# A change to a kernel

A Trainium2 kernel in Tile for eight cores. Each change is traced through the code before it is run; then its result is given, and at the end why.

## The inputs

From the reference program:

~~~python
kernel_name = 'mk_adj_resnorm_d2_adj_64_8d294f'
def setup_float32(seed: int = 0):
    np.random.seed(seed)
    _w = jnp.asarray
    def _rec_inputs():
        import jax
        import jax.numpy as jnp
        _gk = jax.random.key(0)
        x = -0.006082 + 1.001 * jax.random.normal(jax.random.fold_in(_gk, 1), (128, 128, 64), jnp.float32)
        _a = jax.random.bernoulli(jax.random.fold_in(_gk, 2), 0.03125, (128, 128, 128))
        _a = jnp.logical_or(_a, jnp.swapaxes(_a, -1, -2))
        _a = jnp.logical_or(_a, jnp.eye(128, dtype=bool))
        _af = _a.astype(jnp.float32)
        _af = _af * jax.random.uniform(jax.random.fold_in(_gk, 3), (128, 128, 128), jnp.float32, 0.05, 4.42607)
        adj = _af
        return x, adj
    x, adj = _rec_inputs()
    def _L0_gnn_setup():
        import jax, jax.numpy as jnp
        import numpy as np
        key = jax.random.key(0)
        ks = jax.random.split(key, 6)
        B, N, F, H, O = (2, 512, 64, 192, 64)
        x = jax.random.normal(ks[0], (B, N, F), dtype=jnp.float32)
        adj = jax.random.normal(ks[1], (B, N, N), dtype=jnp.float32)
        W1 = jax.random.normal(ks[2], (2 * F, H), dtype=jnp.float32) * (1.0 / np.sqrt(2 * F))
        b1 = jax.random.normal(ks[3], (H,), dtype=jnp.float32) * 0.02
        W2 = jax.random.normal(ks[4], (H, O), dtype=jnp.float32) * (1.0 / np.sqrt(H))
        b2 = jax.random.normal(ks[5], (O,), dtype=jnp.float32) * 0.02
        return {'x': x, 'adj': adj, 'W1': W1, 'b1': b1, 'W2': W2, 'b2': b2}
    _L0_gnn_all = _L0_gnn_setup()
    _L0_gnn_in = {k: v for k, v in _L0_gnn_all.items() if k in ('W1', 'b1', 'W2', 'b2', )}
    del _L0_gnn_all
    def _L1_gnn_setup():
        import jax, jax.numpy as jnp
        import numpy as np
        key = jax.random.key(0)
        ks = jax.random.split(key, 8)
        B, N, D, H, O = (4, 4096, 64, 128, 64)
        feat = jax.random.normal(ks[0], (B, N, D), dtype=jnp.float32)
        adj = jax.random.uniform(ks[1], (B, N, N), dtype=jnp.float32)
        def lin(k, fan_in, fan_out):
            k1, k2 = jax.random.split(k)
            bound = 1.0 / np.sqrt(fan_in)
            W = jax.random.uniform(k1, (fan_in, fan_out), minval=-bound, maxval=bound, dtype=jnp.float32)
            b = jax.random.uniform(k2, (fan_out,), minval=-bound, maxval=bound, dtype=jnp.float32)
            return (W, b)
        W1, b1 = lin(ks[2], D, H)
        W2, b2 = lin(ks[3], H, H)
        W3, b3 = lin(ks[4], H, O)
        return {'feat': feat, 'adj': adj, 'W1': W1, 'b1': b1, 'W2': W2, 'b2': b2, 'W3': W3, 'b3': b3}
    _L1_gnn_all = _L1_gnn_setup()
    _L1_gnn_in = {k: v for k, v in _L1_gnn_all.items() if k in ('W1', 'b1', 'W2', 'b2', 'W3', 'b3', )}
    del _L1_gnn_all
    return {
        "x": x,
        "adj": adj,
        "L0_gnn_W1": _L0_gnn_in["W1"],
        "L0_gnn_b1": _L0_gnn_in["b1"],
        "L0_gnn_W2": _L0_gnn_in["W2"],
        "L0_gnn_b2": _L0_gnn_in["b2"],
        "L1_gnn_W1": _L1_gnn_in["W1"],
        "L1_gnn_b1": _L1_gnn_in["b1"],
        "L1_gnn_W2": _L1_gnn_in["W2"],
        "L1_gnn_b2": _L1_gnn_in["b2"],
        "L1_gnn_W3": _L1_gnn_in["W3"],
        "L1_gnn_b3": _L1_gnn_in["b3"],
    }
def setup_inputs():
    return {k: jnp.asarray(v).astype(jnp.bfloat16) for k, v in setup_float32(0).items()}
~~~

## The kernel

This version passes the check below. Parts that the changes do not touch are left out, as marked.

~~~python
import numpy as np
import ml_dtypes
from contextlib import ExitStack
from concourse import mybir
import concourse.bass as bass
from concourse.libnrt import PhysicalAddress, get_dma_mask_from_physical
from concourse.libnrt_rust import logical_to_physical_core_id
BF = mybir.dt.bfloat16
F32 = mybir.dt.float32
I32 = mybir.dt.int32
OP = mybir.AluOpType
ACTF = mybir.ActivationFunctionType
ENG = mybir.EngineType
COMP = [ENG.PE, ENG.Activation, ENG.DVE, ENG.Pool, ENG.SP]
NB = 16
N = 128
F = 64
H = 192
# ... lines 19 to 26 left out
VL = 18
VR = 2
EXT = VL + N + VR
BANKW = [sum(m + l + r for (_, m, _, l, _, r) in blk) for blk in BLOCKS]
BANKO = [0, BANKW[0], BANKW[0] + BANKW[1]]
# ... lines 32 to 35 left out
    for bi, blk in enumerate(BLOCKS):
# ... lines 37 to 59 left out
def kernel(tc, ins, outs):
    nc = tc.nc
    x, adj, out = ins["x"], ins["adj"], outs[0]
    V, S, G = nc.vector, nc.scalar, nc.gpsimd
    class Tensor:
        clock = 0.0
        def matmul(self, out, lhsT, rhs, **kw):
            n = 1
            for d in rhs.shape[1:]:
                n *= d
            self.clock += max(n, 48) / 1.95 * out.shape[0] / N
            nc.tensor.matmul(out, lhsT=lhsT, rhs=rhs, **kw)
    PE = Tensor()
# ... lines 73 to 93 left out
    with ExitStack() as st:
        cp = st.enter_context(tc.sbuf_pool(name="const", bufs=1))
        big = st.enter_context(tc.sbuf_pool(name="big", bufs=1))
        wk = st.enter_context(tc.sbuf_pool(name="wk", bufs=4))
        rp = st.enter_context(tc.sbuf_pool(name="rp", bufs=6))
        zp = st.enter_context(tc.psum_pool(name="zp", bufs=4))
        pp = st.enter_context(tc.psum_pool(name="pp", bufs=3))
# ... lines 101 to 106 stand in the diff
        def load_adjT(b0, nb):
# ... lines 108 to 115 stand in the diff
        b2b = cp.tile([N, F], BF, name="b2b")
        G1z = cp.tile([N, 2, N], BF, name="G1z")
        G2 = cp.tile([N, N], BF, name="G2")
        G3 = cp.tile([N, F], BF, name="G3")
        gb = cp.tile([N, 2], BF, name="gb")
        g3b = cp.tile([N, F], BF, name="g3b")
        w2 = ins["L0_gnn_W2"]
        b1 = ins["L0_gnn_b1"]
        C0 = 2 * N + EXT
        ONE = cp.tile([N, N], BF, name="ONE")[:]
        NEG = cp.tile([N, N], BF, name="NEG")[:]
        warm = cp.tile([N, 1], F32, name="warm")
        V.memset(warm[:], 0.0)
        epsc = cp.tile([N, 1], F32, name="epsc")
        G.memset(epsc[:], EPS)
        V.memset(ONE, 1.0)
# ... lines 132 to 142 stand in the diff
        for h in range(2):
            nc.scalar.dma_start(out=xz[:, 0, h, h, :], in_=xv[h, :, 0, :])
# ... lines 145 to 152 stand in the diff
        G.dma_start(out=b1c[:, 0:1], in_=b1[0:128].rearrange("(p o) -> p o", o=1))
        for h in range(2):
            hs = slice(64 * h, 64 * h + 64)
            G.dma_start(out=b1c[hs, 1:2], in_=b1[128:192].rearrange("(p o) -> p o", o=1))
        for h in range(2):
            G.dma_start(out=xz[:, 1:, h, h, :], in_=xv[h, :, 1:, :])
        G.dma_start(out=b2b[:], in_=ins["L0_gnn_b2"].rearrange("(o f) -> o f", o=1).broadcast_to([N, F]))
        for h in range(2):
            G.dma_start(out=G1z[64 * h:64 * h + 64, h, :], in_=ins["L1_gnn_W1"][:, :])
        G.dma_start(out=G2[:], in_=ins["L1_gnn_W2"][:, :])
        G.dma_start(out=G3[:], in_=ins["L1_gnn_W3"][:, :])
        G.dma_start(out=gb[:, 0:1], in_=ins["L1_gnn_b1"].rearrange("(p o) -> p o", o=1))
        G.dma_start(out=gb[:, 1:2], in_=ins["L1_gnn_b2"].rearrange("(p o) -> p o", o=1))
        G.dma_start(out=g3b[:], in_=ins["L1_gnn_b3"].rearrange("(o f) -> o f", o=1).broadcast_to([N, F]))
        TC, U_ = cbt[:, 0:N], cbt[:, N:2 * N]
        IE = cbt[:, 2 * N:C0]
        SEL, SELB, I_, CEN = [cbt[:, C0 + i * N:C0 + (i + 1) * N] for i in range(4)]
# ... lines 170 to 174 left out
        b1f = cp.tile([N, 2], F32, name="b1f")
        gbf = cp.tile([N, 3], F32, name="gbf")
        cst = cp.tile([N, 6], F32, name="cst")
        ncen = [0]
        def center(dst, src):
            i = ncen[0]
            ncen[0] += 1
            r0 = src.shape[0]
            m = cst[0:r0, i:i + 1] if r0 == N else cst[64 * (i - 1):64 * i, i:i + 1]
            V.tensor_reduce(m, src, mybir.AxisListType.X, OP.add)
            G.tensor_scalar(m, m, -1.0 / F, None, OP.mult)
            G.tensor_tensor(dst, src, m.broadcast_to([r0, F]), OP.add)
        mT = big.tile([N, NB, N], BF, name="mT")
        Pm = big.tile([N, NB, EXT], BF, name="Pm")
        PmT = big.tile([N, NB, N], BF, name="PmT")
# ... lines 190 to 197 stand in the diff
        x1 = big.tile([N, NB, F], BF, name="x1")
        fin = big.tile([N, 4, 256], BF, name="fin")
        def ps():
            return pp.tile([N, 512], F32, name="pst", tag="pp")
# ... lines 202 to 207 stand in the diff
            mask(4, 4)
            yield 0
            mask(8, 4)
            yield 0
            mask(12, 4)
            yield 500
            dg = ps()
# ... lines 215 to 220 stand in the diff
            for p in range(NB // 2):
                PE.matmul(ct[0:2 * NLEV, p:p + 1], lhsT=flat(ind[:, 2 * p:2 * p + 2, :]), rhs=ONE[:, 0:1], start=True, stop=True, skip_group_check=True)
            V.tensor_scalar(over[:], ct[0:2 * NLEV, 0:NB // 2], capc, None, OP.is_gt)
            yield 700
            fl = ps()
            PE.matmul(fl[0:1, 0:NB // 2], lhsT=ONE[0:2 * NLEV, 0:1], rhs=over[:], start=True, stop=True)
            V.tensor_reduce(flag[:], fl[0:1, 0:NB // 2], mybir.AxisListType.X, OP.max)
            yield 0
        def overflow():
            with tc.sbuf_pool(name="ovp", bufs=1) as op_:
                pf = zp.tile([N, 512], F32, name="z")
                PE.matmul(pf[0:1, 0:NB // 2], lhsT=ONE[0:2 * NLEV, 0:1], rhs=over[:], start=True, stop=True)
                pflag = op_.tile([1, NB // 2], I32, name="pflag")
                V.tensor_copy(pflag[:], pf[0:1, 0:NB // 2])
                cntb = op_.tile([N, 1], BF, name="cntb")
                V.tensor_copy(cntb[:], cntc)
                cr = zp.tile([N, 512], F32, name="z")
                PE.matmul(cr[:, 0:N], lhsT=cntb[:].broadcast_to([N, N]), rhs=I_, start=True, stop=True)
                crow = op_.tile([N, N], F32, name="crow")
                V.tensor_copy(crow[:], cr[:, 0:N])
                pf1 = op_.tile([1, 1], I32, name="pf1")
# ... lines 242 to 249 left out
        def overflow_pair(p, crow):
            nm = "o"
            with tc.sbuf_pool(name="ov" + nm, bufs=1) as op_:
                def z():
                    return zp.tile([N, 512], F32, name="z")
# ... lines 255 to 258 left out
                D = z()
# ... lines 260 to 262 left out
                D = z()
                PE.matmul(D[:, 0:2 * N], lhsT=ONE, rhs=flat(mm[:]), start=True, stop=False)
                for h in range(2):
                    PE.matmul(D[:, h * N:(h + 1) * N], lhsT=mm[:, h, :], rhs=NEG, start=False, stop=(h == 1))
                comp = op_.tile([N, 2, N], BF, name="cm" + nm)
                V.tensor_tensor(comp[:], D[:, 0:2 * N].rearrange("p (b j) -> p b j", b=2), TC[:, None, :].broadcast_to([N, 2, N]), OP.is_lt)
# ... lines 269 to 271 left out
                Rn = op_.tile([N, 2, N], BF, name="Rn" + nm)
                S.activation(flat(Rn[:]), rn[:, 0:2 * N], ACTF.Identity, bias=pbig)
                pc = z()
                for h in range(2):
                    PE.matmul(pc[:, h:h + 1], lhsT=comp[:, h, :], rhs=ONE[:, 0:1], start=True, stop=True, skip_group_check=True)
                pos = op_.tile([N, 2], F32, name="ps" + nm)
                V.tensor_copy(pos[:], pc[:, 0:2])
                pm = op_.tile([N, 2, N], BF, name="pm" + nm)
                for h in range(2):
                    V.tensor_scalar(pm[:, h, :], IE[:, VL:VL + N], pos[:, h:h + 1], None, OP.is_equal)
                rk = z()
                for h in range(2):
                    PE.matmul(rk[:, h * N:(h + 1) * N], lhsT=Rn[:, h, :], rhs=pm[:, h, :], start=True, stop=True, skip_group_check=True)
                Rs = op_.tile([N, 2, N], F32, name="Rs" + nm)
# ... lines 286 to 302 stand in the diff
                V.memset(lev[:], float(LEV0 - 1))
                acc = op_.tile([N, N], F32, name="ac" + nm)
                V.memset(acc[:], 0.0)
                sg = op_.tile([N, 2, N], BF, name="sg" + nm)
                r = op_.tile([N, 3, N], BF, name="r" + nm)
                top = load(mx)
                with tc.For_i(LEV0, top + 1):
                    V.tensor_scalar(lev[:], lev[:], 1.0, None, OP.add)
                    V.tensor_scalar(sg[:], Rs[:], lev[:, 0:1], None, OP.is_equal)
# ... lines 312 to 324 stand in the diff
                    PE.matmul(zy[:, 0:N], lhsT=W2B[:], rhs=r[:, 2, :], start=True, stop=False, skip_group_check=True)
                    for h in range(2):
                        PE.matmul(zy[64 * h:64 * h + 64, 0:N], lhsT=W2A[:], rhs=r[:, h, :], start=False, stop=True, skip_group_check=True)
                    V.tensor_tensor(acc[:], acc[:], zy[:, 0:N], OP.add)
                accb = op_.tile([N, N], BF, name="ab" + nm)
                V.tensor_copy(accb[:], acc[:])
                t4 = z()
                PE.matmul(t4[:, 0:N], lhsT=accb[:], rhs=CEN, start=True, stop=True)
                V.tensor_copy(Ex[:, bass.ds(p * 2, 2), :], t4[:, 0:N].rearrange("p (b f) -> p b f", b=2))
        WT = cp.tile([N, 2, N], BF, name="WT")
        def warm_pe(n):
            d = zp.tile([N, 512], F32, name="z")
            for _ in range(n):
                nc.tensor.matmul(d[:, 0:N], lhsT=ONE, rhs=NEG, start=True, stop=True, skip_group_check=True)
        def weights():
# ... lines 340 to 348 stand in the diff
                V.tensor_copy(WA[hs, h, :], w[hs, 0:128])
                V.tensor_copy(WA[hs, 2, hs], w[hs, 128:192])
            yield
            wt = ps()
            PE.matmul(wt[:, 0:N], lhsT=w1t[:, 0:128], rhs=SELB, start=True, stop=True, skip_group_check=True)
            PE.matmul(wt[0:64, N:2 * N], lhsT=w1t[:, 128:192], rhs=SELB, start=False, stop=True, skip_group_check=True)
            S.copy(WT[:, 0, :], wt[:, 0:N])
            S.copy(WT[0:64, 1, :], wt[0:64, N:2 * N])
            yield 700
# ... lines 358 to 370 stand in the diff
            center(cens["W2A"][:], W2A[:])
            for h in range(2):
                hs = slice(64 * h, 64 * h + 64)
                center(cens["W2B"][hs, hs], W2B[hs, hs])
            center(cens["b2b"][:], b2b[:])
            center(cens["G3"][:], G3[:])
            center(cens["g3b"][:], g3b[:])
            G.tensor_copy(gbf[:, 0:2], gb[:])
        def sums():
            sm = ps()
            PE.matmul(sm[:, 0:F], lhsT=ONE, rhs=cens["G3"][:], start=True, stop=True, skip_group_check=True)
            PE.matmul(sm[:, F:F + 1], lhsT=G2[:], rhs=ONE[:, 0:1], start=True, stop=True, skip_group_check=True)
            V.tensor_tensor(cens["g3s"][:], cens["g3b"][:], sm[:, 0:F], OP.subtract)
            V.tensor_tensor(gbf[:, 2:3], gbf[:, 1:2], sm[:, F:F + 1], OP.subtract)
            yield 0
        def sgen(bs, small, banks):
            for (bi, off, d, m, dl, l, dr, r) in ALL:
                if bi not in banks:
                    continue
                o = BANKO[bi] + off
                V.tensor_scalar(Sg[:, bs, o + l:o + l + m], R[:, bs, VL:VL + m], float(d), None, OP.is_equal)
                if l:
                    small.tensor_scalar(Sg[:, bs, o:o + l], R[:, bs, VL - l:VL], float(dl), None, OP.is_equal)
                if r:
                    small.tensor_scalar(Sg[:, bs, o + l + m:o + l + m + r], R[:, bs, VL + N:VL + N + r], float(dr), None, OP.is_equal)
        def prep(b0, nb, small):
            npair = nb // 2
# ... lines 398 to 408 stand in the diff
            Rn = wk.tile([N, 4, N], BF, name="Rn")
            if b0:
                S.activation(flat(Rn[:])[:, 0:nb * N], rn[:, 0:nb * N], ACTF.Identity, bias=pbig)
            else:
                V.tensor_scalar(flat(Rn[:])[:, 0:nb * N], rn[:, 0:nb * N], BIG + 1, None, OP.add)
            yield 1600
# ... lines 415 to 427 stand in the diff
                for b in range(2):
                    PE.matmul(rk[:, b * EXT:(b + 1) * EXT], lhsT=Rn[:, 2 * q + b, :], rhs=Pm[:, b0 + 2 * q + b, :],
                              start=True, stop=True, skip_group_check=True)
                S.copy(flat(R[:, b0 + 2 * q:b0 + 2 * q + 2, :]), rk[:, 0:2 * EXT])
                yield 700
            sgen(bs, small, (0,))
            yield 700
            sgen(bs, small, (1,))
            yield 700
# ... lines 437 to 448 stand in the diff
                    PE.matmul(t2[:, q * EXT:(q + 1) * EXT], lhsT=xz[:, p0 + q, h, :, :].rearrange("p c f -> p (c f)"),
                              rhs=Pm[:, b0 + 2 * q + h, :], start=(h == 0), stop=(h == 1), skip_group_check=True)
            S.copy(flat(xsT[:, p0:p0 + npair, :]), t2[:, 0:npair * EXT])
# ... lines 452 to 460 stand in the diff
                S.activation(flat(AT[:, p0 + q, 0:2, :]), t4[:, 0:2 * N], ACTF.Identity, bias=b1f[:, 0:1])
                S.activation(AT[:, p0 + q, 2, :], t4[:, 2 * N:3 * N], ACTF.Identity, bias=b1f[:, 1:2])
                yield 600
            gen = corr(b0, nb, degc)
            for q in range(npair):
                corrs[p0 + q] = gen
            side.add(gen)
        corrs = {}
        def corr(b0, nb, degc):
            npair = nb // 2
            p0 = b0 // 2
            bs = slice(b0, b0 + nb)
            yield 300
            atr = wk.tile([N, 2, 3, N], BF, name="atr")
            V.tensor_scalar(atr[:, 0:npair].rearrange("p a b c -> p (a b c)"), AT[:, p0:p0 + npair].rearrange("p a b c -> p (a b c)"), 0.0, None, OP.max)
            pt = ps()
            for b in range(nb):
                PE.matmul(pt[:, b * N:(b + 1) * N], lhsT=Pm[:, b0 + b, VL:VL + N], rhs=I_, start=True, stop=True, skip_group_check=True)
            S.copy(flat(PmT[:, bs, :]), pt[:, 0:nb * N])
            yield 1600
            t5 = ps()
            for b in range(nb):
                PE.matmul(t5[:, 4 * F + b:4 * F + b + 1], lhsT=Pm[:, b0 + b, VL:VL + N], rhs=degc[:, b:b + 1], start=True, stop=True, skip_group_check=True)
            for q in range(npair):
                PE.matmul(t5[:, q * N:(q + 1) * N], lhsT=atr[:, q, 2, :], rhs=cens["W2B"][:], start=True, stop=False, skip_group_check=True)
                for h in range(2):
                    PE.matmul(t5[:, q * N + h * F:q * N + h * F + F], lhsT=atr[:, q, h, :], rhs=cens["W2A"][:], start=False, stop=True, skip_group_check=True)
            ws = wk.tile([N, 4], F32, name="ws")
# ... lines 489 to 495 stand in the diff
            cs = slice(BANKO[bi], BANKO[bi] + w)
            if bi == 0:
                V.scalar_tensor_tensor(r[:, cs].rearrange("p (l s) -> p l s", l=NMAX), z[:, 0:w].rearrange("p (l s) -> p l s", l=NMAX), -1.0,
                                       AT[:, p, u, None, :].broadcast_to([N, NMAX, N]), OP.mult, OP.max)
            else:
                S.activation(r[:, cs], z[:, 0:w], ACTF.Relu, bias=b1f[:, (u // 2):(u // 2) + 1])
        def aadd(z, u, bi, p):
            if bi:
                for (bb, off, d, m, dl, l, dr, rr) in ALL:
                    if bb == bi:
                        PE.matmul(z[:, off:off + l + m + rr], lhsT=WA[:, u, :], rhs=xsT[:, p, VL - l:VL + m + rr], start=False, stop=True, skip_group_check=True)
        def main_a(p, u):
            if u not in rstore.setdefault(p, {}):
                rstore[p][u] = rp.tile([N, E], BF, name="r")
# ... lines 510 to 516 stand in the diff
        def main_b(p, between=lambda: None):
            r = rstore.setdefault(p, {})[2] = rp.tile([N, E], BF, name="r")
            zs = []
            for bi in range(3):
# ... lines 521 to 527 stand in the diff
            yield
            for bi in range(1, 3):
                aadd(zs[bi], 2, bi, p)
                evac(2, bi, r, zs[bi], p)
                yield
        ystore = {}
        def w2b(p):
            Y = yp.tile([N, 512], F32, name="Y")
            ystore[p] = Y
            rs = rstore[p]
            for i, (bi, off, d, m, dl, l, dr, rr) in enumerate(ALL):
                o = BANKO[bi] + off
                PE.matmul(Y[:, VL - l:VL + m + rr], lhsT=W2B[:], rhs=rs[2][:, o:o + l + m + rr], start=(i == 0), stop=False, skip_group_check=True)
                if i == 6:
                    yield
            yield
        def w2a(p):
            a = 2 * p
# ... lines 546 to 557 stand in the diff
            if tail[0] and turn[0] % 2:
                return zp.tile([N, 512], F32, name="z")
            return ps()
        def epi(p):
# ... lines 562 to 580 stand in the diff
                PE.matmul(l0[:, h * F:(h + 1) * F], lhsT=PmT[:, a + h, :], rhs=ysb[:, h * F:(h + 1) * F], start=False, stop=(h == 1), skip_group_check=True)
            yield from layernorm(l0, 2, x1[:, a:a + 2, :])
        def layernorm(ps_, nb, dst, rows=slice(0, N), last=False):
            rn = rows.stop - rows.start
            src = ps_
            if tail[0]:
                yield 300
            else:
                src = wk.tile([N, nb * F], F32, name="lnsrc%d" % nb)
                S.copy(src[rows, :], ps_[rows, 0:nb * F])
                yield 600
            stt = wk.tile([N, nb, 6], F32, name="bnst%d" % nb)
            mv = wk.tile([N, nb, 2], F32, name="bnmv%d" % nb)
            for b in range(nb):
                V.bn_stats(stt[rows, b, :], src[rows, b * F:(b + 1) * F])
            for b in range(nb):
                V.bn_aggr(mv[rows, b, :], stt[rows, b, :])
            rs_ = wk.tile([N, nb], F32, name="rstd%d" % nb)
            val = src[rows, 0:nb * F].rearrange("p (b f) -> p b f", b=nb)
            rsb = rs_[rows, :, None].broadcast_to([rn, nb, F])
            if last:
                S.activation(rs_[rows, :], mv[rows, :, 1], ACTF.Sqrt, bias=epsc[rows, :])
                yield 1400
                V.reciprocal(rs_[rows, :], rs_[rows, :])
                V.tensor_tensor(dst[rows], val, rsb, OP.mult)
            else:
                G.tensor_scalar(rs_[rows, :], mv[rows, :, 1], EPS, None, OP.add)
                G.tensor_tensor(rs_[rows, :], rs_[rows, :], halfc[rows, :].broadcast_to([rn, nb]), OP.pow)
                yield 1800 if nb == 2 else 2500
                V.tensor_tensor(dst[rows], val, rsb, OP.mult)
            yield 400
# ... lines 612 to 617 stand in the diff
                V.tensor_scalar(dst[1][:, 0:w], e[:, 0:w], 1.0, None, OP.min)
                yield 500
            else:
                yield 1300
                V.tensor_scalar(e[:, 0:w], e[:, 0:w], 1.0, -1.0, OP.min, OP.add)
                V.scalar_tensor_tensor(dst[0][:, 0:w], src[:, 0:w], bias, e[:, 0:w], OP.add, OP.max)
                yield 1400
        def layer1(b0, nb):
            npair = nb // 2
            g, r0 = b0 // 4, 32 * (b0 % 4)
            rows = slice(r0, r0 + 32 * nb)
            split = b0 >= 12
            ag = tps()
            for q in range(npair):
                for h in range(2):
                    b = b0 + 2 * q + h
                    PE.matmul(ag[64 * h:64 * h + 64, q * N:(q + 1) * N], lhsT=x1[:, b, :], rhs=adjT[:, b, :], start=True, stop=True, skip_group_check=True)
            agb = wk.tile([N, 2 * N], BF, name="agb")
            S.copy(agb[:, 0:npair * N], ag[:, 0:npair * N])
            x1b = wk.tile([N, 4, F], BF, name="x1b")
            g3 = cens["g3s"] if split else cens["g3b"]
            G.tensor_tensor(x1b[:, 0:nb, :], x1[:, b0:b0 + nb, :], g3[:, None, :].broadcast_to([N, nb, F]), OP.add)
            yield 600
            w = npair * N
# ... lines 642 to 644 left out
            h1 = [wk.tile([N, 512], BF, name="h1%d" % i) for i in range(1 + split)]
            yield from elu(h1p, gbf[:, 0:1], h1, 2 * w)
            h2p = tps()
            for i, t in enumerate(h1):
                PE.matmul(h2p[:, 0:2 * w], lhsT=G2[:], rhs=t[:, 0:2 * w], start=(i == 0), stop=(i == split))
            h2 = [wk.tile([N, 512], BF, name="h2%d" % i) for i in range(1 + split)]
# ... lines 651 to 656 stand in the diff
            for c in range(4):
# ... lines 658 to 664 stand in the diff
                for c in range(4):
                    for b in range(nb):
                        q, h = b // 2, b % 2
# ... lines 668 to 677 stand in the diff
            def add(self, gen):
                self.q.append([gen, 0.0])
            def step(self, c):
# ... lines 681 to 699 left out
        every = big.tile([N, 8, 4, 256], BF, name="every")
        side = Side()
        preps = {}
        def add_prep(key, b0, nb):
            preps[key] = prep(b0, nb, G)
            side.add(preps[key])
        epis = {}
        def epi_layer1(p):
            yield from epis[p]
            if p < 4:
                side.finish(epis[p - 1])
# ... lines 711 to 716 stand in the diff
        waits = []
# ... lines 718 to 724 stand in the diff
                phys = [logical_to_physical_core_id(arm.logical - me + r, arm.node_id_4) for r in range(8)]
                dst = PhysicalAddress.from_phys(phys[0], node_id=arm.node_id_4)
                masks = [get_dma_mask_from_physical(p_, phys[0]) for p_ in phys]
                if me == 0:
# ... lines 729 to 735 stand in the diff
                                      pid=dst.pnc, routing_id=dst.rid, dma_engine_mask=masks[me])
            waits[:] = [None] * len(waits) + new
        def manual():
            return tc.manual_schedule(engines={ENG.PE, ENG.Activation, ENG.DVE, ENG.Pool})
# ... lines 740 to 746 stand in the diff
            for q in PSTART.get(p, []):
                b0, nb = PREPS[q]
                add_prep(q, b0, nb)
# ... lines 750 to 762 left out
        def finish_w2(p):
# ... lines 764 to 766 left out
            side.add(epi_layer1(p) if p % 2 or p >= 4 else epis[p])
# ... lines 768 to 786 left out
        G.memset(Ex[:], 0.0)
        degs = check_degrees()
        side.add(degs)
        side.add(wg)
        pair(0)
        side.finish(degs)
# ... lines 793 to 798 stand in the diff
        man.__enter__()
        for p in range(1, 5):
            if p == 3:
                side.add(sums())
            pair(p)
        G.memset(every[0:1, 0, 0, 0:1], 0.0)
        man.__exit__(None, None, None)
        with tc.collective(replica_groups=[list(range(8))], shared_outs=[every[:]], sems=NPIECE) as cc:
# ... lines 807 to 815 left out
            for p in range(5, 8):
                pair(p)
                if len(pieces) > len(waits):
# ... lines 819 to 821 left out
            while side.q:
                side.earliest()
                if NPIECE - 1 > len(waits) < len(pieces):
                    ship()
            ship(True)
~~~

## The check

Each version is built for the chip and then run in the instruction-level simulator with its race detector on. The run must end, and the outputs must be finite and agree with the reference within bounds. A version can fail by a data race, a semaphore race, a deadlock, NaN or inf, wrong values, a read of memory that it has not written, or a refusal by the build. The simulator fills memory that was never written with NaN and refuses most reads of bytes that still belong to an earlier tile. Tile gives a tile its slot at its first write; tiles of one tag take their slots in the order in which the code first writes them, while other ready work may be reordered; a deadlock over slots is found when the kernel is built. The race detector takes semaphore waits and drains, with what follows from them, as order. Queue order serves between TensorE's matmuls and transposes, except in the row-tile case below; on another engine it does not order a compute instruction's write after an earlier compute instruction's read, whatever the distance. It also counts as data races, when nothing orders them, two engines on one PSUM bank and 32-partition quadrant, reads included; two matmuls from different row tiles of one tiling mode into one bank and quadrant; and two Pool instructions in which different Q7 cores both read or both write the same 16 partitions, the cores being counted from each operand's start partition. A wait on an engine's compute instruction covers its earlier compute instructions. Most reads of SBUF or PSUM bytes last written under another tensor's name are refused, padding included.

## Change 1, to the kernel above

~~~diff
--- before.py
+++ after.py
@@ -101,6 +101,7 @@
         yp = st.enter_context(tc.psum_pool(name="yp", bufs=1))
         adjT = big.tile([N, NB, N], BF, name="adjT")
         xz = big.tile([N, NB // 2, 2, 2, F], BF, name="xz")
+        xT = big.tile([N, NB, N], BF, name="xT")
         cbt = cp.tile([N, NCB], BF, name="cbt")
         cft = cp.tile([N, 4 + NLEV], F32, name="cft")
         w1t = cp.tile([N, H], BF, name="w1t")
@@ -108,8 +109,12 @@
             nc.sync.dma_start_transpose(
                 out=adjT[:, b0:b0 + nb, :].rearrange("p b j -> p (b j)"),
                 in_=adj[b0:b0 + nb].rearrange("b j k -> (b j) k"))
+        def load_xT(b0, nb):
+            nc.sync.dma_start_transpose(
+                out=xT[0:64, b0:b0 + nb, :].rearrange("p b j -> p (b j)"),
+                in_=x[b0:b0 + nb].rearrange("b j f -> (b j) f"))
         WA = cp.tile([N, 3, N], BF, name="WA")
-        WB = cp.tile([N, 2 * H + 2 * F], BF, name="WB")
+        WB = cp.tile([N, H + F], BF, name="WB")
         W2A = cp.tile([N, F], BF, name="W2A")
         W2B = cp.tile([N, N], BF, name="W2B")
         b1c = cp.tile([N, 2], BF, name="b1c")
@@ -132,11 +137,13 @@
         V.memset(NEG, -1.0)
         for t in (WA, WB, W2B, G1z):
             V.memset(t[:], 0.0)
+        G.memset(xT[64:128, :, :], 0.0)
         V.memset(xz[:, :, 0, 1, :], 0.0)
         V.memset(xz[:, :, 1, 0, :], 0.0)
         xv = x.rearrange("(p h) j f -> h j p f", h=2)
         S.activation(warm[:], warm[:], ACTF.Exp)
         load_adjT(0, 2)
+        load_xT(0, 2)
         nc.scalar.dma_start(out=cbt[:, 0:C0], in_=cb_d[:, 0:C0])
         nc.sync.dma_start(out=w1t[:], in_=ins["L0_gnn_W1"][:, :])
         nc.scalar.dma_start(out=cbt[:, C0:], in_=cb_d[:, C0:])
@@ -145,8 +152,10 @@
         nc.sync.dma_start(out=cft[:], in_=cf_d[:, :])
         load_adjT(2, 2)
         nc.sync.dma_start(out=W2A[:], in_=w2[0:128, :])
-        for g in range(1, 4):
-            load_adjT(4 * g, 4)
+        load_adjT(4, 4)
+        load_xT(2, 14)
+        load_adjT(8, 4)
+        load_adjT(12, 4)
         for h in range(2):
             hs = slice(64 * h, 64 * h + 64)
             G.dma_start(out=W2B[hs, hs], in_=w2[128:192, :])
@@ -190,8 +199,7 @@
         R = big.tile([N, NB, EXT], BF, name="R")
         Sg = big.tile([N, NB, E], BF, name="Sg")
         xsT = big.tile([N, NB // 2, EXT], BF, name="xsT")
-        xT = big.tile([N, NB // 2, N], BF, name="xT")
-        Pk = big.tile([N, NB // 2, 2 * H + 2 * F], BF, name="Pk")
+        Pk = big.tile([N, NB // 2, 2, H + F], BF, name="Pk")
         AT = big.tile([N, NB // 2, 3, N], BF, name="AT")
         M4 = big.tile([N, NB, N], BF, name="M4")
         Bw = big.tile([N, NB, F], BF, name="Bw")
@@ -202,6 +210,7 @@
         def flat(ap):
             return ap.rearrange("p a b -> p (a b)")
         Ex = big.tile([N, NB, F], BF, name="Ex")
+        degs_ = cp.tile([N, NB], F32, name="degs")
         flag = cp.tile([1, 1], I32, name="flag")
         over = cp.tile([2 * NLEV, NB // 2], BF, name="over")
         def check_degrees():
@@ -215,6 +224,7 @@
             for b in range(NB):
                 PE.matmul(dg[:, b:b + 1], lhsT=mT[:, b, :], rhs=ONE[:, 0:1], start=True, stop=True, skip_group_check=True)
             ind = cp.tile([N, NB, NLEV], BF, name="ind")
+            V.tensor_copy(degs_[:], dg[:, 0:NB])
             V.tensor_tensor(ind[:], dg[:, 0:NB, None].broadcast_to([N, NB, NLEV]), levs[:, None, :].broadcast_to([N, NB, NLEV]), OP.is_ge)
             yield 1200
             ct = ps()
@@ -286,17 +296,16 @@
                 gt = op_.tile([N, 2, N], F32, name="gt" + nm)
                 V.tensor_tensor(gt[:], rk[:, 0:2 * N].rearrange("p (b j) -> p b j", b=2), crow[:, None, :].broadcast_to([N, 2, N]), OP.is_gt)
                 V.tensor_tensor(Rs[:], rk[:, 0:2 * N].rearrange("p (b j) -> p b j", b=2), gt[:], OP.mult)
-                t1 = z()
                 t2 = z()
                 for h in range(2):
                     xh = xx[:, h, :, :].rearrange("p c f -> p (c f)")
-                    PE.matmul(t1[:, 0:N], lhsT=xh, rhs=I_, start=(h == 0), stop=(h == 1), skip_group_check=True)
                     PE.matmul(t2[:, 0:N], lhsT=xh, rhs=pm[:, h, :], start=(h == 0), stop=(h == 1), skip_group_check=True)
-                xt = op_.tile([N, 2, N], BF, name="xt" + nm)
-                S.copy(xt[:, 0, :], t1[:, 0:N])
-                S.copy(xt[:, 1, :], t2[:, 0:N])
+                xt = op_.tile([N, 3, N], BF, name="xt" + nm)
+                V.tensor_copy(xt[:, 0:2, :], xT[:, bass.ds(p * 2, 2), :])
+                S.copy(xt[:, 2, :], t2[:, 0:N])
                 t3 = z()
-                PE.matmul(t3[:, 0:2 * H], lhsT=xt[:, 0, :], rhs=WB[:, 0:2 * H], start=True, stop=True)
+                for h in range(2):
+                    PE.matmul(t3[:, h * H:(h + 1) * H], lhsT=xt[:, h, :], rhs=WB[:, 0:H], start=True, stop=True, skip_group_check=True)
                 pk = op_.tile([N, 2 * H], BF, name="pk" + nm)
                 S.copy(pk[:], t3[:, 0:2 * H])
                 lev = op_.tile([N, 1], F32, name="lv" + nm)
@@ -312,13 +321,13 @@
                     zz, zm, zy = z(), z(), z()
                     for u in range(2):
                         PE.matmul(zz[:, u * N:(u + 1) * N], lhsT=pk[:, u * H:u * H + 128], rhs=sg[:, u, :], start=True, stop=False, skip_group_check=True)
-                        PE.matmul(zz[:, u * N:(u + 1) * N], lhsT=WA[:, u, :], rhs=xt[:, 1, :], start=False, stop=True, skip_group_check=True)
+                        PE.matmul(zz[:, u * N:(u + 1) * N], lhsT=WA[:, u, :], rhs=xt[:, 2, :], start=False, stop=True, skip_group_check=True)
                         PE.matmul(zm[:, u * N:(u + 1) * N], lhsT=ONE, rhs=sg[:, u, :], start=True, stop=True, skip_group_check=True)
                     for h in range(2):
                         hs = slice(64 * h, 64 * h + 64)
                         PE.matmul(zz[hs, 2 * N:3 * N], lhsT=pk[:, h * H + 128:h * H + H], rhs=sg[:, h, :], start=True, stop=False, skip_group_check=True)
                         PE.matmul(zm[hs, 2 * N:3 * N], lhsT=ONE[:, 0:64], rhs=sg[:, h, :], start=True, stop=True, skip_group_check=True)
-                    PE.matmul(zz[:, 2 * N:3 * N], lhsT=WA[:, 2, :], rhs=xt[:, 1, :], start=False, stop=True, skip_group_check=True)
+                    PE.matmul(zz[:, 2 * N:3 * N], lhsT=WA[:, 2, :], rhs=xt[:, 2, :], start=False, stop=True, skip_group_check=True)
                     S.activation(flat(r[:, 0:2, :]), zz[:, 0:2 * N], ACTF.Relu, bias=b1f[:, 0:1])
                     S.activation(r[:, 2, :], zz[:, 2 * N:3 * N], ACTF.Relu, bias=b1f[:, 1:2])
                     V.tensor_tensor(flat(r[:]), flat(r[:]), zm[:, 0:3 * N], OP.mult)
@@ -340,9 +349,7 @@
             w = zp.tile([N, 512], F32, name="z")
             PE.matmul(w[:, 0:H], lhsT=SEL, rhs=w1t[:], start=True, stop=True, skip_group_check=True)
             PE.matmul(w[:, H:2 * H], lhsT=SELB, rhs=w1t[:], start=False, stop=True, skip_group_check=True)
-            for h in range(2):
-                hs = slice(64 * h, 64 * h + 64)
-                S.copy(WB[hs, h * H:h * H + H], w[hs, H:2 * H])
+            S.copy(WB[0:64, 0:H], w[0:64, H:2 * H])
             yield
             for h in range(2):
                 hs = slice(64 * h, 64 * h + 64)
@@ -358,13 +365,13 @@
             v = ps()
             PE.matmul(v[:, 0:F], lhsT=WT[:, 0, :], rhs=W2A[:], start=True, stop=False, skip_group_check=True)
             PE.matmul(v[:, 0:F], lhsT=WT[0:64, 1, :], rhs=W2B[0:64, 0:64], start=False, stop=True, skip_group_check=True)
-            for h in range(2):
-                hs = slice(64 * h, 64 * h + 64)
-                S.copy(WB[hs, 2 * H + h * F:2 * H + h * F + F], v[hs, 0:F])
+            S.copy(WB[0:64, H:], v[0:64, 0:F])
             yield 600
             t3 = ps()
-            PE.matmul(t3[:, 0:2 * F], lhsT=xT[:, 0, :], rhs=WB[:, 2 * H:], start=True, stop=True)
-            S.copy(Pk[:, 0, 2 * H:], t3[:, 0:2 * F])
+            for h in range(2):
+                PE.matmul(t3[:, h * F:(h + 1) * F], lhsT=xT[:, h, :], rhs=WB[:, H:], start=True, stop=True, skip_group_check=True)
+            S.copy(Pk[:, 0, :, H:], t3[:, 0:2 * F].rearrange("p (h f) -> p h f", h=2))
+            yield 0
         cens = {n: cp.tile([N, w], BF, name=n + "c") for n, w in (("W2A", F), ("W2B", N), ("b2b", F), ("G3", F), ("g3b", F), ("g3s", F))}
         def center_weights():
             G.memset(cens["W2B"][:], 0.0)
@@ -398,11 +405,17 @@
             p0 = b0 // 2
             bs = slice(b0, b0 + nb)
             D = ps()
-            PE.matmul(D[:, 0:nb * N], lhsT=ONE, rhs=flat(mT[:, bs, :]), start=True, stop=False)
-            for b in range(nb):
-                PE.matmul(D[:, b * N:(b + 1) * N], lhsT=mT[:, b0 + b, :], rhs=NEG, start=False, stop=(b == nb - 1))
+            late = b0 >= 4
+            PE.matmul(D[:, 0:nb * N], lhsT=ONE, rhs=flat(mT[:, bs, :]), start=True, stop=late)
+            if not late:
+                for b in range(nb):
+                    PE.matmul(D[:, b * N:(b + 1) * N], lhsT=mT[:, b0 + b, :], rhs=NEG, start=False, stop=(b == nb - 1))
             comp = wk.tile([N, 4, N], BF, name="comp")
-            V.tensor_tensor(comp[:, 0:nb, :], D[:, 0:nb * N].rearrange("p (b j) -> p b j", b=nb), TC[:, None, :].broadcast_to([N, nb, N]), OP.is_lt)
+            if late:
+                for b in range(nb):
+                    V.scalar_tensor_tensor(comp[:, b, :], D[:, b * N:(b + 1) * N], degs_[:, b0 + b:b0 + b + 1], TC, OP.subtract, OP.is_lt)
+            else:
+                V.tensor_tensor(comp[:, 0:nb, :], D[:, 0:nb * N].rearrange("p (b j) -> p b j", b=nb), TC[:, None, :].broadcast_to([N, nb, N]), OP.is_lt)
             rn = ps()
             for b in range(nb):
                 PE.matmul(rn[:, b * N:(b + 1) * N], lhsT=mT[:, b0 + b, :], rhs=U_, start=True, stop=True, skip_group_check=True)
@@ -415,13 +428,15 @@
             pc = ps()
             for b in range(nb):
                 PE.matmul(pc[:, b:b + 1], lhsT=comp[:, b, :], rhs=ONE[:, 0:1], start=True, stop=True, skip_group_check=True)
-                PE.matmul(pc[:, nb + b:nb + b + 1], lhsT=mT[:, b0 + b, :], rhs=ONE[:, 0:1], start=True, stop=True, skip_group_check=True)
+                if not late:
+                    PE.matmul(pc[:, nb + b:nb + b + 1], lhsT=mT[:, b0 + b, :], rhs=ONE[:, 0:1], start=True, stop=True, skip_group_check=True)
             posc = wk.tile([N, 8], F32, name="posc")
-            V.tensor_copy(posc[:, 0:2 * nb], pc[:, 0:2 * nb])
+            w = nb if late else 2 * nb
+            V.tensor_copy(posc[:, 0:w], pc[:, 0:w])
             degc = wk.tile([N, 4], BF, name="degc")
             for b in range(nb):
                 V.tensor_scalar(Pm[:, b0 + b, :], IE, posc[:, b:b + 1], None, OP.is_equal)
-            G.tensor_copy(degc[:, 0:nb], posc[:, nb:2 * nb])
+            G.tensor_copy(degc[:, 0:nb], degs_[:, bs] if late else posc[:, nb:2 * nb])
             yield 1500
             for q in range(npair):
                 rk = ps()
@@ -437,12 +452,6 @@
             sgen(bs, small, (2,))
             V.tensor_scalar(M4[:, bs, :], R[:, bs, VL:VL + N], float(NMAX), None, OP.is_le)
             yield 700
-            t1 = ps()
-            for q in range(npair):
-                for h in range(2):
-                    PE.matmul(t1[:, q * N:(q + 1) * N], lhsT=xz[:, p0 + q, h, :, :].rearrange("p c f -> p (c f)"), rhs=I_,
-                              start=(h == 0), stop=(h == 1), skip_group_check=True)
-            S.copy(flat(xT[:, p0:p0 + npair, :]), t1[:, 0:npair * N])
             t2 = ps()
             for q in range(npair):
                 for h in range(2):
@@ -452,9 +461,10 @@
             yield 1000
             for q in range(npair):
                 t3 = ps()
-                w = 2 * H + 2 * F if b0 else 2 * H
-                PE.matmul(t3[:, 0:w], lhsT=xT[:, p0 + q, :], rhs=WB[:, 0:w], start=True, stop=True)
-                S.copy(Pk[:, p0 + q, 0:w], t3[:, 0:w])
+                w = H + F if b0 else H
+                for h in range(2):
+                    PE.matmul(t3[:, h * w:(h + 1) * w], lhsT=xT[:, b0 + 2 * q + h, :], rhs=WB[:, 0:w], start=True, stop=True, skip_group_check=True)
+                S.copy(Pk[:, p0 + q, :, 0:w], t3[:, 0:2 * w].rearrange("p (h f) -> p h f", h=2))
                 t4 = ps()
                 for u in range(3):
                     PE.matmul(t4[:, u * N:(u + 1) * N], lhsT=WA[:, u, :], rhs=xsT[:, p0 + q, VL:VL + N], start=True, stop=True, skip_group_check=True)
@@ -489,7 +499,12 @@
             V.tensor_scalar(ws[:, 0:nb], t5[:, 4 * F:4 * F + nb], cntc, 0.0, OP.subtract, OP.min)
             V.tensor_tensor(Bw[:, bs, :], t5[:, 0:nb * F].rearrange("p (b f) -> p b f", b=nb),
                             ws[:, 0:nb, None].broadcast_to([N, nb, F]), OP.mult)
+            if b0 == 0:
+                while not checked:
+                    yield 1000
+            G.tensor_tensor(Bw[:, bs, :], Bw[:, bs, :], Ex[:, bs, :], OP.add)
             yield 500
+        checked = []
         rstore = {}
         def evac(u, bi, r, z, p):
             w = BANKW[bi]
@@ -510,7 +525,7 @@
             for bi in range(3):
                 w = BANKW[bi]
                 z = zp.tile([N, 512], F32, name="z")
-                PE.matmul(z[:, 0:w], lhsT=Pk[:, p, u * H:u * H + 128], rhs=Sg[:, 2 * p + u, BANKO[bi]:BANKO[bi] + w], start=True, stop=(bi == 0), skip_group_check=True)
+                PE.matmul(z[:, 0:w], lhsT=Pk[:, p, u, 0:128], rhs=Sg[:, 2 * p + u, BANKO[bi]:BANKO[bi] + w], start=True, stop=(bi == 0), skip_group_check=True)
                 aadd(z, u, bi, p)
                 evac(u, bi, rstore[p][u], z, p)
                 yield
@@ -521,7 +536,7 @@
                 w = BANKW[bi]
                 z = zp.tile([N, 512], F32, name="z")
                 for h in range(2):
-                    PE.matmul(z[64 * h:64 * h + 64, 0:w], lhsT=Pk[:, p, h * H + 128:h * H + H], rhs=Sg[:, 2 * p + h, BANKO[bi]:BANKO[bi] + w], start=True, stop=(bi == 0), skip_group_check=True)
+                    PE.matmul(z[64 * h:64 * h + 64, 0:w], lhsT=Pk[:, p, h, 128:H], rhs=Sg[:, 2 * p + h, BANKO[bi]:BANKO[bi] + w], start=True, stop=(bi == 0), skip_group_check=True)
                 zs.append(z)
             between()
             evac(2, 0, r, zs[0], p)
@@ -546,12 +561,13 @@
             Y = ystore[p]
             rs = rstore[p]
             for h in range(2):
-                PE.matmul(Y[64 * h:64 * h + 64, VL:VL + N], lhsT=Pk[:, p, 2 * H + h * F:2 * H + h * F + F], rhs=M4[:, a + h, :], start=False, stop=False, skip_group_check=True)
+                PE.matmul(Y[64 * h:64 * h + 64, VL:VL + N], lhsT=Pk[:, p, h, H:], rhs=M4[:, a + h, :], start=False, stop=False, skip_group_check=True)
             for (bi, off, d, m, dl, l, dr, rr) in ALL:
                 o = BANKO[bi] + off
                 for h in range(2):
                     PE.matmul(Y[64 * h:64 * h + 64, VL - l:VL + m + rr], lhsT=W2A[:], rhs=rs[h][:, o:o + l + m + rr], start=False, stop=True, skip_group_check=True)
         tail = [False]
+        nexp = [0]
         turn = [0]
         def tps():
             turn[0] += 1
@@ -562,19 +578,30 @@
             a = 2 * p
             Y = ystore[p]
             yb = wk.tile([N, EXT], BF, name="yb")
-            S.copy(yb[:, 0:VL], Y[:, 0:VL][:, ::-1])
-            S.copy(yb[:, VL:], Y[:, VL:EXT])
-            yield 700
+            if p == NB // 2 - 1:
+                S.copy(yb[:, 0:VL], Y[:, 0:VL][:, ::-1])
+                S.copy(yb[:, VL:], Y[:, VL:EXT])
+                yield 700
+            else:
+                yv = wk.tile([N, VL + VR], F32, name="yv")
+                S.copy(yv[:, 0:VL], Y[:, 0:VL])
+                S.copy(yv[:, VL:], Y[:, VL + N:EXT])
+                S.copy(yb[:, VL:VL + N], Y[:, VL:VL + N])
+                yield 600
+                V.tensor_tensor(yv[:, VL - VR:VL], yv[:, VL - VR:VL], yv[:, VL:][:, ::-1], OP.add)
+                V.tensor_tensor(yb[:, VL:2 * VL], yb[:, VL:2 * VL], yv[:, 0:VL][:, ::-1], OP.add)
+                yield 1300
             tp = tps()
-            PE.matmul(tp[:, 0:N], lhsT=yb[:, VL:VL + N], rhs=CEN, start=True, stop=False, skip_group_check=True)
-            PE.matmul(tp[0:VL, 0:N], lhsT=yb[:, 0:VL], rhs=CEN, start=False, stop=False, skip_group_check=True)
-            PE.matmul(tp[0:VR, 0:N], lhsT=yb[:, VL + N:EXT], rhs=CEN, start=False, stop=False, skip_group_check=True)
-            PE.matmul(tp[:, 0:N], lhsT=I_, rhs=flat(Ex[:, a:a + 2, :]), start=False, stop=True, skip_group_check=True)
+            PE.matmul(tp[:, 0:N], lhsT=yb[:, VL:VL + N], rhs=CEN, start=True, stop=True, skip_group_check=True)
+            if p == NB // 2 - 1:
+                PE.matmul(tp[0:VL, 0:N], lhsT=yb[:, 0:VL], rhs=CEN, start=False, stop=True, skip_group_check=True)
+                PE.matmul(tp[0:VR, 0:N], lhsT=yb[:, VL + N:EXT], rhs=CEN, start=False, stop=True, skip_group_check=True)
             ysb = wk.tile([N, N], BF, name="ysb")
             V.tensor_tensor(ysb[:], tp[:, 0:N], flat(Bw[:, a:a + 2, :]), OP.add)
-            yield 800
+            yield 1000
             l0 = tps()
-            PE.matmul(l0[:, 0:N], lhsT=xT[:, p, :], rhs=CEN, start=True, stop=False, skip_group_check=True)
+            for h in range(2):
+                PE.matmul(l0[:, h * F:(h + 1) * F], lhsT=xT[:, a + h, :], rhs=CEN[:, 0:F], start=(h == 0), stop=False, skip_group_check=True)
             for h in range(2):
                 PE.matmul(l0[:, h * F:(h + 1) * F], lhsT=mT[:, a + h, :], rhs=cens["b2b"][:], start=False, stop=False, skip_group_check=True)
             for h in range(2):
@@ -612,6 +639,7 @@
         def elu(src, bias, dst, w):
             e = wk.tile([N, 512], BF, name="elue")
             S.activation(e[:, 0:w], src[:, 0:w], ACTF.Exp, bias=bias)
+            nexp[0] += 1
             if len(dst) == 2:
                 V.tensor_scalar(dst[0][:, 0:w], src[:, 0:w], bias, 0.0, OP.add, OP.max)
                 yield 600
@@ -651,6 +679,17 @@
             el = elu(h2p, gbf[:, 2:3] if split else gbf[:, 1:2], h2, 2 * w)
             yield next(el)
             o3 = tps()
+            if g < 3:
+                PE.matmul(o3[:, 0:nb * F], lhsT=I_, rhs=flat(x1b[:, 0:nb, :]), start=True, stop=False, skip_group_check=True)
+                yield from el
+                for b in range(nb):
+                    q, h = b // 2, b % 2
+                    PE.matmul(o3[:, b * F:(b + 1) * F], lhsT=h2[0][:, h * w + q * N:h * w + q * N + N], rhs=cens["G3"][:], start=False, stop=True, skip_group_check=True)
+                c0 = b0 % 4 * F
+                yield from layernorm(o3, nb, fin[:, g, c0:c0 + nb * F].rearrange("p (b f) -> p b f", f=F))
+                if b0 % 4 + nb == 4:
+                    pieces.append((g, slice(0, N)))
+                return
             iv = I_.rearrange("p (j c) -> p j c", c=4)
             def oc(b, c):
                 return o3[r0 + 32 * b:r0 + 32 * b + 32, c * F:(c + 1) * F]
@@ -658,7 +697,7 @@
                 for b in range(nb):
                     PE.matmul(oc(b, c), lhsT=iv[:, :, c], rhs=x1b[:, b, :], start=(c == 0), stop=False, skip_group_check=True)
             yield from el
-            last = b0 == NB - 2
+            last = nexp[0] == 2 * NB // 2 - 4
             if last:
                 S.activation(warm[:], warm[:], ACTF.Sqrt)
             for i, t in enumerate(h2):
@@ -668,10 +707,7 @@
                         hv = t[:, h * w + q * N:h * w + q * N + N].rearrange("p (j c) -> p j c", c=4)
                         PE.matmul(oc(b, c), lhsT=hv[:, :, c], rhs=cens["G3"][:], start=False, stop=(i == split), skip_group_check=True)
             yield from layernorm(o3, 4, fin[:, g, :].rearrange("p (c f) -> p c f", c=4), rows, last)
-            if nb == 4 or g == 3:
-                pieces.append((g, rows))
-            elif r0:
-                pieces.append((g, slice(0, N)))
+            pieces.append((g, rows))
         class Side:
             def __init__(self):
                 self.q = []
@@ -711,6 +747,13 @@
                 yield from layer1(2 * p - 2, 4)
             else:
                 yield from layer1(2 * p, 2)
+        oj = out.rearrange("(r g b) j f -> j g b r f", g=4, b=4)
+        def store(src, rows, cores, g):
+            if g == 3:
+                nc.sync.dma_start(out=ov[rows, cores, g, :], in_=src)
+            else:
+                for b in range(4):
+                    nc.sync.dma_start(out=oj[:, g, b, cores, :], in_=src[:, :, b * F:(b + 1) * F])
         ov = out[:, :, :].rearrange("b j o -> (b j o)").rearrange("(r g p f) -> p r g f", g=4, p=N, f=256)
         pieces = []
         NPIECE = 5
@@ -718,7 +761,7 @@
         def send(cc, final):
             new = [(i, pieces[i]) for i in range(len(waits), len(pieces))]
             for _, (g, rows) in new:
-                nc.sync.dma_start(out=ov[rows, 0, g, :], in_=fin[rows, g, :])
+                store(fin[rows, g:g + 1, :], rows, slice(0, 1), g)
             old = [w for w in waits if w is not None]
             for arm in tc.SwitchCoreId([ENG.Pool, ENG.SP]):
                 me = arm.logical % 8
@@ -729,7 +772,7 @@
                     for i, (g, rows) in old + (new if final else []):
                         cc.wait_entry_barrier(synchronizes=[every[:, :, g, :]])
                         cc.wait_inc(cc.sems[i], sum(bin(m).count("1") for m in masks[1:]), acquire=[every[rows, 1:8, g, :]])
-                        nc.sync.dma_start(out=ov[rows, 1:8, g, :], in_=every[rows, 1:8, g, :])
+                        store(every[rows, 1:8, g, :], rows, slice(1, 8), g)
                 else:
                     for i, (g, rows) in new:
                         cc.remote_dma(every[rows, me, g, :], fin[rows, g, :], remote_sem=cc.sems[i],
@@ -740,7 +783,7 @@
         def mask(b0, nb):
             V.tensor_scalar(mT[:, b0:b0 + nb, :], adjT[:, b0:b0 + nb, :], 0.0, None, OP.is_gt)
         PREPS = {1: (2, 2), 2: (4, 2), 3: (6, 4), 5: (10, 4), 7: (14, 2)}
-        PSTART = {0: [1, 2], 1: [3], 2: [5], 4: [7]}
+        PSTART = {0: [1], 1: [2, 3], 3: [5], 4: [7]}
         def pair(p):
             if p in preps:
                 side.finish(preps[p])
@@ -793,6 +836,7 @@
         side.finish(wg)
         man.__exit__(None, None, None)
         fv = load(flag)
+        checked.append(True)
         with tc.If(fv > 0, preferred_fallthrough_block=False):
             overflow()
         man = manual()
~~~

### Trace

1. The hunks, in order.
- `xT` becomes `[N, NB, N]`, loaded by transposing DMA (`load_xT`); `WB` shrinks to `[N, H + F]`; rows 64:128 of `xT` are zeroed on Pool.
- `load_xT(0, 2)` and `load_xT(2, 14)` join the sync queue.
- `Pk` becomes `[N, 8, 2, H + F]`; the new `degs_` is `[N, 16]` F32.
- `overflow_pair` loses `t1`; `xt` gets three planes.
- `weights` fills `WB[0:64]` only.
- `prep` gains `late`, and its transposes through `t1` go.
- `corr` adds `Ex` into `Bw`, and for `b0 == 0` waits for `checked`.
- `epi` folds edges through `yv` on VectorE, except for p = 7.
- `l0` takes two matmuls; `nexp` decides `last`.
- `layer1` gets a node-major path for g < 3, and `store` handles two layouts.
- `PSTART` moves preps 2 and 5 later.

2. `load_xT`. The source is `[nb*128, 64]` bf16, the destination `xT[0:64, b0:b0+nb, :]` as `[64, nb*128]`. Is a 64-wide input legal? The Trainium skill's DMA page requires HWDGE, an SBUF destination, a 2-byte dtype and a partition count that is a multiple of 16. It adds that software can fall back to a rearranged access pattern when the free dim is below 128. Then each element is a descriptor: 64*1792 = 114688, over 16 engines 7168, against 65535. All transposes are on sync, so there is one stream. Whether this builder takes the fallback is not printed; that remains a small risk.

3. Coverage of `xT`. DMAs fill rows 0:64 for b = 0,1 and 2..15; `G.memset(xT[64:128, :, :], 0.0)` fills the rest, on disjoint partitions. Is the memset's Q7 mapping, counted from partition 64, a clash? No other Pool instruction printed touches `xT`, so the bytes are its own; but the Q7 rule needs no shared bytes, so that alone does not rule a clash out. Every matmul reader comes later in the code, under the same name.

4. `WB` rows 64:128 stay zero from `V.memset`, and the `xT` rows there are zero, so the contraction gives 64 real terms. `S.copy(WB[0:64, 0:H], w[0:64, H:2 * H])` is the old h = 0 copy, and `WB[0:64, H:]` takes the old h = 0 copy of `v`.

5. `Pk`. For prep 0, w = 192: columns 0:192 and 192:384, copied to `Pk[:, 0, :, 0:192]`. `weights` fills `Pk[:, 0, :, 192:256]` from b = 0,1. For later preps w = 256 and 2w = 512, exactly one bank. Each `start=True` clears the bank's bits, but neither half accumulates afterwards. Readers `Pk[:, p, u, 0:128]`, `[128:H]` and `[H:]` match the old slices.

6. `late`. Old D was deg_j − deg_i, the second term from `mT` against `NEG`. New D is deg_j, and `scalar_tensor_tensor(comp, D, degs_, TC, subtract, is_lt)` gives (deg_j − deg_i) < TC. `degs_` copies `dg`, which is `mT.T @ ONE`, so deg_i sits on the partition. There is one PSUM input and the scalar is `[N, 1]` F32. Who writes `degs_` first? `check_degrees`, ended by `side.finish(degs)`; the first late prep (b0 = 4) starts in `pair(1)`, after that. Prep 1 (b0 = 2), started in `pair(0)`, is not late.

7. `posc` with late: w = nb, only columns 0:nb are read, and `degc` comes from `degs_[:, bs]`. The removed degree columns have no reader left.

8. `PSTART`. Prep 2 and prep 3 start in pair 1, before `pair(2)` and `pair(3)` finish them; prep 5 starts in 3, prep 7 in 4. All keys are added before use.

9. `corr(0)` spins on `checked`, appended after `side.finish(wg)`. Could the trace spin for ever? Only if something before that line finishes this generator. The printed calls there finish `degs` and `wg`; the body of `pair` is partly left out. The spin advances by 1000 each time, so an earliest-first queue still proceeds.

10. Could corr for b0 = 2 add `Ex` before `overflow` writes it? Only `b0 == 0` is guarded. Prep 1 begins during `pair(0)` and its corr comes after many long yields; `Ex` was zeroed before `pair(0)`. An early add loses something only if the flag is set, which no printed line shows. This is a possibility, not a certainty.

11. `epi` folding. The old code added Y[17−j] to row j for j < 18, and Y[146+j] for j < 2. The new code does `yv[16:18] += yv[18:20]` reversed, so yv[17] gains Y[146] and yv[16] gains Y[147]; then `yb[VL+j] += yv[17−j]`. j = 0 receives Y[17] + Y[146], j = 1 receives Y[16] + Y[147], which agrees. Unwritten columns of `yb` are unread for p < 7; p = 7 writes them all. The three Y copies precede the first yield, so Y's single slot is released no later than before.

12. `l0`. h = 0 with start clears the bank and writes columns 0:64; h = 1 without start meets clear bits in 64:128 and overwrites. By the Trainium skill's PSUM page that is the sanctioned idiom for disjoint columns. Later matmuls accumulate.

13. `layer1`, g < 3. `o3[:, 0:nb*F]` opens with `I_` against `x1b`, then each b adds `h2 @ G3` over 64 columns. `split` is false there, so h2 has one tile and `g3b` is the right bias. `fin[:, g, c0:...]` has c0 = (b0 % 4)*64: 0 for b0 = 0, 4, 8 and 128 for 10, all 256 columns covered. Pieces: after b0 = 0, 4, 10, then 12 and 14: five, equal to `NPIECE`.

14. `store`. `oj` is `[j, g, b, r, f]`; the source `[N, 1, 256]` cut by b gives `[N, 1, 64]`, and for `every[rows, 1:8, g, :]` `[N, 7, 64]`. These match. For g = 3 the old `ov` layout is kept with a slice for the core. `wait_inc` with its `acquire` still precedes the reads.

15. `last`. Six `layer1` runs with two `elu` each make 12 Exps; 2*16//2 − 4 = 12. If both g = 3 runs or neither see 12, each normalizes correctly by either path.

16. PSUM slots. `o3` is held open across `elu`, as it was; one `t1` tile per prep is gone. The altered prep starts shift the interleaving over three `pp` slots. The order through `Side` is left out, so a slot cycle cannot be shown.

17. Space: `xT` +2048 B, `WB` −512 B, `degs_` and `yv` under 1 KiB: small growth.

18. Weighing: no certain fault appears. The riskiest new access is the read of `degs_` by late preps, closed by `side.finish(degs)` ahead of `pair(1)`. What remains is the Q7 mapping of step 3, the 64-wide transpose, slot interleaving, and the unguarded `Ex` for b0 = 2. The forecast is a pass.

Verdict before the run: it passes the check (chance of passing: 79 in 100).

### Result

The version passed the check.

## Why change 1 passed

A near version read memory that it had not written, or went out of bounds:

~~~text
concourse.bass_interp.WorkerFailure: Worker process crashed during simulation: 1 (exit code 1), 2 (exit code 1), 3 (exit code 1), 4 (exit code 1), 5 (exit code 1), 6 (exit code 1), 7 (exit code 1), 8 (exit code 1)
Worker 1 raised RuntimeError: Attempt to read data for sbuf tensor degs_193 (id: 43) accessed memory that's uninitialized
(The other workers' errors are in this exception's `raised`, and on stderr.)
~~~

From that version to this one:

~~~diff
--- before.py
+++ after.py
@@ -784,5 +784,5 @@
             V.tensor_scalar(mT[:, b0:b0 + nb, :], adjT[:, b0:b0 + nb, :], 0.0, None, OP.is_gt)
         PREPS = {1: (2, 2), 2: (4, 2), 3: (6, 4), 5: (10, 4), 7: (14, 2)}
-        PSTART = {0: [1, 2], 1: [3], 2: [5], 4: [7]}
+        PSTART = {0: [1], 1: [2, 3], 3: [5], 4: [7]}
         def pair(p):
             if p in preps:
~~~

The risk is the new read of `degs_`. A late prep (`late = b0 >= 4`) takes the degree from `degs_` in `V.scalar_tensor_tensor(... degs_[:, b0 + b:b0 + b + 1], TC, ...)` and in `G.tensor_copy(degc[:, 0:nb], ...)`. The only writer is `V.tensor_copy(degs_[:], dg[:, 0:NB])`, which `check_degrees` traces only after the masks of all 16 adjacencies. Tile takes dependencies from the code's order, so a read traced before that write gets no wait for it.

`PSTART = {0: [1], 1: [2, 3], ...}` keeps the order right. `pair(0)` now starts only prep 1, with b0 = 2, which is not late. Prep 2, with b0 = 4, starts in `pair(1)`, after `side.finish(degs)`.

In the near version `0: [1, 2]` put prep 2 on the side queue during `pair(0)`, before that finish. Its message says that `degs_193` was read uninitialized. The two versions differ only in `PSTART`. The reading instruction is likely prep 2's `scalar_tensor_tensor`, its first read of `degs_`; the message does not name it, and the order inside `Side` is left out. The rule comes from the message and the stated check: most reads of memory never written are refused.

On a chip. No chip run of this version is shown, and a pass in the simulator leaves that open.

The trace in hindsight. The forecast was right. Step 6 decided it: it asked who writes `degs_` first and closed on `side.finish(degs)` before `pair(1)`, noting that prep 1, the one started in `pair(0)`, is not late. Step 8 listed the moved starts. Steps 9 and 16 rested on left-out lines of `pair` and `Side`, and step 2 on a fallback of the builder. The pass settles for these inputs that the 64-wide transpose builds, that the `checked` loop ends, and that the slots do not deadlock. It does not settle step 10: whether `corr` for b0 = 2 could add `Ex` before `overflow` writes it when the flag is set. The passing version has that unguarded line; whether these inputs set the flag is not printed.

To carry over. When a generator-scheduled kernel replaces a locally computed value with a shared buffer, check that each read of it is placed after the write, for instance by starting the consumer only after the line that finishes the generator writing it, since Tile makes a read wait for a write only where the code places the read after it.
